# A change to a kernel

A Trainium2 kernel in raw Bass. Each change is traced through the code before it is run; then its result is given, and at the end why.

## The inputs

From the reference program:

~~~python
kernel_name = 'mk_sandwich_d2_jaxref_r8_be8f3e'
~~~

The reference program's inputs, by name, type and shape:

~~~text
L0_attn_x: float32 [4, 1024, 128]
L0_attn_Wqkv: float32 [384, 128]
L0_attn_Wout: float32 [128, 128]
L0_ffn_w_ln1: float32 [128]
L0_ffn_Wq: float32 [128, 1024]
L0_ffn_Wkva: float32 [128, 48]
L0_ffn_Wkvb: float32 [16, 512]
L0_ffn_Wo: float32 [1024, 128]
L0_ffn_w_ln2: float32 [128]
L0_ffn_Wgate: float32 [128, 8]
L0_ffn_expert_bias: float32 [8]
L0_ffn_Wg: float32 [8, 128, 64]
L0_ffn_Wu: float32 [8, 128, 64]
L0_ffn_Wd: float32 [8, 64, 128]
L0_ffn_sWg: float32 [1, 128, 64]
L0_ffn_sWu: float32 [1, 128, 64]
L0_ffn_sWd: float32 [1, 64, 128]
L1_attn_w_qkv: float32 [128, 384]
L1_ffn_U1: float32 [128, 32]
L1_ffn_V1: float32 [32, 512]
L1_ffn_b1: float32 [512]
L1_ffn_U2: float32 [512, 32]
L1_ffn_V2: float32 [32, 128]
L1_ffn_b2: float32 [128]
~~~

## The kernel

This version passes the check below. Parts that the changes do not touch are left out, as marked.

~~~python
from contextlib import ExitStack
import concourse.bass as bass
from concourse import mybir
import numpy as np
P = 128
F32 = mybir.dt.float32
BF16 = mybir.dt.bfloat16
ALU = mybir.AluOpType
ACT = mybir.ActivationFunctionType
AX_X = mybir.AxisListType.X
BATCH, T, C = 4, 1024, 128
TOK = BATCH * T
TILES = TOK // P
CH = 512
CT = CH // P
HALVES = T // CH
# ... lines 17 to 25 left out
BASE = 1
# ... lines 27 to 32 left out
RANK, DFF = 32, 512
# ... lines 34 to 66 left out
def build(nc, ins, consts, out):
    stack = ExitStack()
    with stack:
# ... lines 70 to 72 left out
        def sem(name):
            phase_sems.append(nc.alloc_semaphore(name=name))
            nc.sync.sem_inc(phase_sems[-1], BASE)
            return phase_sems[-1]
# ... lines 77 to 97 left out
        x_res = sb("x_res", [P, TILES, C])
# ... lines 99 to 103 left out
        FOLDED = ("wq_nope", "wkvb_z", "wo_nope")
        TABLES = ("cos_q", "sin_q", "cos_k", "sin_k")
        w_sb = {n: sb("w_" + n, list(a.shape)) for n, a in consts.items() if n not in FOLDED + TABLES}
        wabs = sb("wabs", [C, NQ // 2, 2, LAT, QUAD])
        wout_m = sb("wout_m", [P, 2, C])
        ps = stack.enter_context(nc.psum_tensor("ps", [P, 8, UNIT], F32))
# ... lines 110 to 125 left out
        def work(*shape, dt=F32, parts=P):
            n = int(np.prod(shape))
            words = n if dt == F32 else (n + 1) // 2
            a = area[0:parts, area_at[0]:area_at[0] + words]
            area_at[0] += words
            assert area_at[0] <= 24576
            if dt != F32:
                a = a.bitcast(dt)
            names = "abcde"[:len(shape)]
            if len(shape) > 1:
                a = a.rearrange("p (" + " ".join(names) + ") -> p " + " ".join(names),
                                **{k: v for k, v in zip(names[1:], shape[1:])})
            return a
# ... lines 139 to 145 left out
        with nc.Block() as block:
            @block.sync
            def _(sp):
                sp.dma_start(x_res[:, :, :], ins["x"].rearrange("b (t p) c -> p (b t) c", p=P)).then_inc(ld_w, 16)
                for n, w in w_sb.items():
                    sp.dma_start(w[tuple(slice(None) for _ in w.shape)], consts[n]).then_inc(ld_w, 16)
                sp.wait_ge(ld_w, 16 * (1 + len(w_sb)) + BASE)
# ... lines 153 to 166 left out
            def _(pe):
                pe.wait_ge(ld_w, 16 * (1 + len(w_sb)) + BASE)
# ... lines 169 to 191 left out
        def tiles_of(res, b, u):
            return res[:, bass.ds((b * HALVES + u) * CT, CT), :]
        class Norm:
            def __init__(self, name):
# ... lines 196 to 203 left out
                self.s_out = sem(name + "_out")
            def stats(self, dve, b, u, src):
                dve.wait_ge(self.s_ve, 2 * b + BASE)
                for t in range(CT):
                    i = nc.vector.bn_stats(self.bn[:, u, t, :], src[:, t, :])
                i.then_inc(self.s_bn, 1)
                wait_alone(dve, self.s_bn, 2 * b + u + 1)
                for t in range(CT):
                    i = nc.vector.bn_aggr(self.mv[:, u, t, :], self.bn[:, u, t, :])
                i.then_inc(self.s_mv, 1)
            def inverse(self, pool, b, u):
                wait_alone(pool, self.s_mv, 2 * b + u + 1, (self.s_out, 2 * b))
                nc.gpsimd.tensor_scalar(self.ve[:, u, :], self.mv[:, u, :, 1], EPS, None, ALU.add).then_inc(self.s_ve, 1)
                pool.wait_ge(self.s_ve, 2 * b + u + 1 + BASE)
                nc.gpsimd.tensor_tensor(self.rstd[:, u, :], self.ve[:, u, :], minus_half[:, :], ALU.pow)\
                    .then_inc(self.s_rstd, 1)
            def apply(self, dve, b, u, src, dst):
                dve.wait_ge(self.s_rstd, 2 * b + u + 1 + BASE)
                for t in range(CT):
                    i = nc.vector.tensor_scalar(dst[:, t, :], src[:, t, :], self.mv[:, u, t, 0:1],
                                                self.rstd[:, u, t:t + 1], ALU.subtract, ALU.mult)
                i.then_inc(self.s_out, 1)
        class RootMean:
            def __init__(self, name):
# ... lines 228 to 235 left out
                self.s_out = sem(name + "_out")
            def squares(self, act, b, u, src):
# ... lines 238 to 244 left out
            def inverse(self, pool, b, u):
                wait_alone(pool, self.s_ms, 2 * b + u + 1, (self.s_out, 2 * b))
                nc.gpsimd.tensor_scalar(self.ve[:, u, :], self.ms[:, u, :], EPS, None, ALU.add).then_inc(self.s_ve, 1)
                pool.wait_ge(self.s_ve, 2 * b + u + 1 + BASE)
                nc.gpsimd.tensor_tensor(self.rinv[:, u, :], self.ve[:, u, :], minus_half[:, :], ALU.pow)\
                    .then_inc(self.s_rinv, 1)
            def apply(self, act, b, u, src, dst, dst_free):
                wait_alone(act, self.s_rinv, 2 * b + u + 1, dst_free)
                for t in range(CT):
                    i = nc.scalar.activation(dst[:, t, :], src[:, t, :], ACT.Copy, scale=self.rinv[:, u, t:t + 1])
                i.then_inc(self.s_out, 1)
        def transpose_chunk(bank, src):
# ... lines 257 to 262 stand in the diff
            xn = work(2, CT, C)
            xnT = work(2, CH)
            rest = work(2, 2, CH)
            parts = work(2, 2, 3, CH, dt=BF16)
            v_pad = work(2, CT, HEADS, VW)
            s_pad = sem(name + "_pad")
            s_T = sem(name + "_T")
            s_xT = sem(name + "_xT")
# ... lines 271 to 277 left out
            s_st = [sem(name + f"_st{u}") for u in range(2)]
            with nc.Block() as block:
                @block.vector
                def _(dve):
# ... lines 282 to 284 left out
                    with dve.Fori(0, BATCH) as b:
                        for u in range(2):
                            norm.stats(dve, b, u, tiles_of(x_res, b, u))
                        for u in range(2):
                            dve.wait_ge(s_T, 2 * b + BASE)
                            norm.apply(dve, b, u, tiles_of(x_res, b, u), xn[:, u, :, :])
                        for u in range(2):
# ... lines 292 to 297 left out
                            dve.wait_ge(s_st[u], 16 * 7 * b + BASE)
# ... lines 299 to 312 left out
                def _(pe):
                    with pe.Fori(0, BATCH) as b:
                        for u in range(2):
                            pe.wait_ge(norm.s_out, 2 * b + u + 1 + BASE)
                            pe.wait_ge(s_xT, 2 * b + BASE)
                            transpose_chunk(u, xn[:, u, :, :]).then_inc(s_T, 1)
                        for u in range(2):
                            pe.wait_ge(s_xT, 2 * b + u + 1 + BASE)
# ... lines 321 to 330 left out
                def _(act):
                    with act.Fori(0, BATCH) as b:
                        for u in range(2):
                            act.wait_ge(s_T, 2 * b + u + 1 + BASE)
                            act.wait_ge(s_v, 2 * b + BASE)
                            nc.scalar.activation(xnT[:, u, :], ps[:, u, :], ACT.Copy).then_inc(s_xT, 1)
                        for u in range(2):
                            act.wait_ge(s_st[u], 16 * 7 * b + BASE)
# ... lines 339 to 347 left out
                def _(sp):
                    sp.wait_ge(s_pad, 2 + BASE)
                    with sp.Fori(0, BATCH) as b:
                        for u in range(2):
                            sp.wait_ge(s_vp, 2 * b + u + 1 + BASE)
                            sp.dma_start(
                                v8_d[bass.ds(b * T + u * CH, CH), :].rearrange("(t p) w -> p t w", p=P),
                                v_pad[:, u, :, :, :].rearrange("p t h w -> p t (h w)")).then_inc(s_st[u], 16)
                            sp.wait_ge(s_p3, 4 * b + 2 * u + 2 + BASE)
                            for s, d in enumerate((q8_d, k8_d)):
                                for part in range(3):
                                    sp.dma_start(
                                        d[bass.ds(b * NQ, NQ), :, part, :, :, u * CH:(u + 1) * CH]
                                        .rearrange("n a d h t -> n a (d h) t"),
                                        parts[:, u, s, part, :]).then_inc(s_st[u], 16)
                    for u in range(2):
                        sp.wait_ge(s_st[u], 16 * 7 * BATCH + BASE)
# ... lines 365 to 727 left out
        def finish_heads8(name, wo):
            area_at[0] = 0
            norm = Norm(name + "ln")
# ... lines 731 to 736 left out
            s_T = sem(name + "_T")
# ... lines 738 to 741 left out
            s_y = sem(name + "_y")
            s_yc = sem(name + "_yc")
            s_res = sem(name + "_res")
            s_nr = sem(name + "_nr")
            with nc.Block() as block:
                @block.sync
                def _(sp):
                    with sp.Fori(0, BATCH) as b:
                        for u in range(2):
                            sp.wait_ge(s_T, 4 * 2 * b + BASE)
# ... lines 752 to 755 left out
                def _(pe):
                    pe.sem_inc(s_rd, 0) if False else None
                    with pe.Fori(0, BATCH) as b:
                        for u in range(2):
                            pe.wait_ge(s_ld[u], 16 * (b + 1) + BASE)
                            for t in range(CT):
# ... lines 762 to 765 left out
                                i.then_inc(s_T, 1)
                        if wo is not None:
# ... lines 768 to 771 left out
                            for u in range(2):
# ... lines 773 to 777 left out
                                i.then_inc(s_y, 1)
                @block.scalar
                def _(act):
                    if wo is not None:
                        with act.Fori(0, BATCH) as b:
                            for u in range(2):
                                act.wait_ge(s_T2, 2 * b + u + 1 + BASE)
                                act.wait_ge(s_y, 2 * b + BASE)
                                nc.scalar.activation(onT[:, u, :], ps[:, 2 + u, :], ACT.Copy).then_inc(s_c2, 1)
                            for u in range(2):
                                act.wait_ge(s_y, 2 * b + u + 1 + BASE)
                                act.wait_ge(s_res, 2 * b + BASE)
                                nc.scalar.activation(y[:, u, :, :].rearrange("p a b -> p (a b)"), ps[:, 4 + u, :],
                                                     ACT.Copy).then_inc(s_yc, 1)
# ... lines 792 to 797 left out
                def _(dve):
                    dve.sem_inc(s_on, 2)
                    with dve.Fori(0, BATCH) as b:
                        for u in range(2):
                            if wo is not None:
                                dve.wait_ge(s_T2, 2 * b + BASE)
                            else:
                                dve.wait_ge(norm.s_out, 2 * b + BASE)
                            for t in range(CT):
                                dve.wait_ge(s_T, 8 * b + 4 * u + t + 1 + BASE)
# ... lines 808 to 820 left out
                        for u in range(2):
                            src = (y if wo is not None else on)[:, u, :, :]
                            norm.apply(dve, b, u, src, src)
                            dve.wait_ge(norm.s_out, 2 * b + u + 1 + BASE)
                            nc.vector.tensor_tensor(tiles_of(x_res, b, u), tiles_of(x_res, b, u), src, ALU.add)\
                                .then_inc(s_res, 1)
        def project_latent():
            name = "pl"
            area_at[0] = 0
            norm = Norm(name + "ln")
            rms = RootMean(name + "rm")
            xr = work(2, CT, C)
            xrT = work(2, CH)
            JOBS = 7
# ... lines 835 to 837 left out
            rest = work(JOBS, CH)
# ... lines 839 to 845 left out
            s_T = sem(name + "_T")
            s_xT = sem(name + "_xT")
# ... lines 848 to 857 left out
            s_st = [sem(f"{name}_st{j}") for j in range(JOBS)]
            tab = {True: ("cos_k", "sin_k"), False: ("cos_q", "sin_q")}
            def job(b, u, j):
                return b * 2 * JOBS + u * JOBS + j, (u * JOBS + j) % 2, (MD if j == 6 else P), j not in (4, 5)
            def stores(j):
                return 6 if j == JOBS - 1 else 3
# ... lines 864 to 879 stand in the diff
            with nc.Block() as block:
                @block.vector
                def _(dve):
                    nc.vector.memset(v_pad, 0.0).then_inc(s_pad, 1)
                    dve.wait_ge(s_pad, 1 + BASE)
                    nc.vector.memset(v_pad[:, :, :, LAT:LAT + 1], 1.0).then_inc(s_pad, 1)
                    dve.sem_inc(s_cs, 2)
                    dve.wait_ge(s_tab, 16 * len(TABLES) + BASE)
                    def statistics(b, u):
                        norm.stats(dve, b, u, tiles_of(x_res, b, u))
                    def apply(b, u):
                        dve.wait_ge(rms.s_out, 2 * b + BASE)
                        dve.wait_ge(s_xst[u], 16 * b + BASE)
                        norm.apply(dve, b, u, tiles_of(x_res, b, u), xx[:, u, :, :])
# ... lines 894 to 898 left out
                    def jobs(b, u, ahead):
                        dve.wait_ge(s_v, 2 * b + u + 1 + BASE)
                        dve.wait_ge(s_vst[u], 16 * b + BASE)
                        nc.vector.tensor_copy(v_pad[:, u, :, 0:LAT],
                                              ps[:, 2 + u, 0:CT * LAT].rearrange("p (t r) -> p t r", t=CT))\
                            .then_inc(s_vp, 1)
                        for j in range(JOBS):
                            n, r, rows, rot = job(b, u, j)
                            dve.wait_ge(s_mm, n + 1 + JOBS + BASE)
                            if rot:
                                dve.wait_ge(s_val, n + BASE)
                                cs, sn = tab[j == 6]
                                nc.vector.tensor_tensor(t_cos[0:rows, r, :], ps[0:rows, 4 + 2 * r, :],
                                                        table[cs][:, u * CH:(u + 1) * CH], ALU.mult)
                                nc.vector.tensor_tensor(t_sin[0:rows, r, :], ps[0:rows, 5 + 2 * r, :],
                                                        table[sn][:, u * CH:(u + 1) * CH], ALU.mult)\
                                    .then_inc(s_cs, 1)
                            else:
                                dve.wait_ge(s_r1, n + 1 + BASE)
                                nc.vector.tensor_copy(val[:, j, :], ps[:, 4 + 2 * r, :]).then_inc(s_cs, 1)
# ... lines 919 to 925 stand in the diff
                    run_chunks(dve, jobs, (statistics, apply), drain)
                @block.gpsimd
                def _(pool):
                    pool.sem_inc(rms.s_go, 1)
                    pool.sem_inc(s_val, 1)
                    pool.sem_inc(s_r1, JOBS)
                    def first_rest(b, u, j):
# ... lines 933 to 935 left out
                        nc.gpsimd.tensor_tensor(rest[0:rows, j, :], val[0:rows, j, :],
                                                parts[0:rows, j, 0, :], ALU.subtract).then_inc(s_r1, 1)
                    def jobs(b, u, ahead):
                        for j in range(JOBS):
                            n, r, rows, rot = job(b, u, j)
                            if rot:
                                wait_alone(pool, s_cs, n + 1 + 2, (s_r1, n + 1))
                                nc.gpsimd.tensor_tensor(val[0:rows, j, :], t_cos[0:rows, r, :],
                                                        t_sin[0:rows, r, :], ALU.add).then_inc(s_val, 1)
                            else:
                                pool.wait_ge(s_cs, n + 1 + 2 + BASE)
                                pool.wait_ge(s_val, n + 1 + BASE)
                                pool.sem_inc(s_val, 1)
                            old = behind(u, j, 1)
# ... lines 950 to 956 stand in the diff
                @block.tensor
                def _(pe):
                    pe.sem_inc(s_mm, JOBS)
                    def turn(b, u):
                        pe.wait_ge(rms.s_out, 2 * b + u + 1 + BASE)
                        pe.wait_ge(s_xT, 2 * b + BASE)
                        transpose_chunk(u, xr[:, u, :, :]).then_inc(s_T, 1)
                    def jobs(b, u, ahead):
                        pe.wait_ge(s_xT, 2 * b + u + 1 + BASE)
                        pe.wait_ge(s_vp, 2 * b + BASE)
                        for t in range(CT):
                            i = nc.tensor.matmul(ps[:, 2 + u, t * LAT:(t + 1) * LAT],
                                                 xrT[:, u, t * P:(t + 1) * P], w_sb["wkva"][:, 0:LAT],
                                                 start=True, stop=True)
                        i.then_inc(s_v, 1)
                        for j in range(JOBS):
                            n, r, rows, rot = job(b, u, j)
                            pe.wait_ge(s_cs, n + 1 + BASE)
                            if j < 4:
                                wa, wb = w_sb["wq_rope"][:, j, :], w_sb["wq_rope_sw"][:, j, :]
                            elif j < 6:
                                wa = wabs[:, j - 4, :, :, :].rearrange("p a b c -> p (a b c)")
                            else:
                                wa, wb = w_sb["wkva"][:, :], w_sb["wkva_sw"][:, :]
                            i = nc.tensor.matmul(ps[0:rows, 4 + 2 * r, :], wa, xrT[:, u, :], start=True, stop=True)
                            if rot:
                                i = nc.tensor.matmul(ps[0:rows, 5 + 2 * r, :], wb, xrT[:, u, :],
# ... lines 984 to 990 stand in the diff
                        act.wait_ge(norm.s_out, 2 * b + u + 1 + BASE)
                        rms.squares(act, b, u, xx[:, u, :, :])
                    def apply(b, u):
                        rms.apply(act, b, u, xx[:, u, :, :], xr[:, u, :, :], (s_T, 2 * b))
                    def copy_turned(b, u):
                        act.wait_ge(s_T, 2 * b + u + 1 + BASE)
                        act.wait_ge(s_mm, JOBS * (2 * b + u) + BASE)
                        nc.scalar.activation(xrT[:, u, :], ps[:, u, :], ACT.Copy, scale=w_sb["ln1"][:, 0:1])\
                            .then_inc(s_xT, 1)
                    def second_part(b, u, j):
                        n, r, rows, rot = job(b, u, j)
                        act.wait_ge(s_r1, n + 1 + JOBS + BASE)
                        nc.scalar.activation(parts[0:rows, j, 1, :], rest[0:rows, j, :], ACT.Copy)\
                            .then_inc(s_p2, 1)
                    def jobs(b, u, ahead):
                        for j in range(JOBS):
                            n, r, rows, rot = job(b, u, j)
                            act.wait_ge(s_val, n + 2 + BASE)
                            act.wait_ge(s_st[j], 16 * stores(j) * (2 * b + u) + BASE)
                            nc.scalar.activation(parts[0:rows, j, 0, :], val[0:rows, j, :], ACT.Copy)\
                                .then_inc(s_p1, 1)
# ... lines 1012 to 1018 stand in the diff
                    sp.wait_ge(s_pad, 2 + BASE)
                    sp.sem_inc(s_p3, JOBS)
                    for n in TABLES:
                        sp.dma_start(table[n], consts[n]).then_inc(s_tab, 16)
                    def store_xx(b, u):
                        sp.wait_ge(norm.s_out, 2 * b + u + 1 + BASE)
                        sp.dma_start(xx_d[bass.ds(b * T + u * CH, CH), :].rearrange("(t p) c -> p t c", p=P),
                                     xx[:, u, :, :]).then_inc(s_xst[u], 16)
                    def jobs(b, u, ahead):
                        sp.wait_ge(s_vp, 2 * b + u + 1 + BASE)
                        sp.dma_start(vm_d[bass.ds(b * T + u * CH, CH), :].rearrange("(t p) w -> p t w", p=P),
                                     v_pad[:, u, :, :]).then_inc(s_vst[u], 16)
                        tok = slice(u * CH, (u + 1) * CH)
                        for j in range(JOBS):
                            n, r, rows, rot = job(b, u, j)
                            wait_alone(sp, s_p3, n + 1 + JOBS)
                            if j < 4:
                                for part in range(3):
                                    sp.dma_start(qm_d[bass.ds(b * NQ + j, 1), part, LAT:MD, :, tok]
                                                 .rearrange("n r h t -> (n r h) t"),
                                                 parts[:, j, part, :]).then_inc(s_st[j], 16)
                            elif j < 6:
                                for part in range(3):
                                    sp.dma_start(qm_d[bass.ds(b * NQ + 2 * (j - 4), 2), part, 0:LAT, :, tok]
                                                 .rearrange("n r h t -> n (r h) t"),
                                                 parts[:, j, part, :]).then_inc(s_st[j], 16)
                            else:
                                for t in range(6):
                                    sp.dma_start(kterm_d[t // 2][bass.ds(b, 1), (t % 2) * MD:(t % 2 + 1) * MD, tok]
# ... lines 1048 to 1054 stand in the diff
                    for j in range(JOBS):
                        sp.wait_ge(s_st[j], 16 * stores(j) * 2 * BATCH + BASE)
        x2_res = v_buf[:, :, :].rearrange("p a b -> p (a b)").rearrange("p (t c) -> p t c", c=C)
        def finish_latent():
            name = "fl"
            area_at[0] = 0
            oT = work(2, NQ, CH)
            rden = work(2, CT, HEADS)
            on = work(2, CT, 2 * P)
            onT = work(2, 2, CH)
# ... lines 1065 to 1067 left out
            s_T = sem(name + "_T")
# ... lines 1069 to 1072 left out
            s_y = sem(name + "_y")
            s_x2 = sem(name + "_x2")
            with nc.Block() as block:
                @block.sync
                def _(sp):
                    with sp.Fori(0, BATCH) as b:
                        for u in range(2):
                            sp.wait_ge(s_T, 8 * b + BASE)
# ... lines 1081 to 1088 left out
                def _(pe):
                    with pe.Fori(0, BATCH) as b:
                        for u in range(2):
                            pe.wait_ge(s_ld[u], 16 * (b + 1) + BASE)
                            for t in range(CT):
# ... lines 1094 to 1097 left out
                                i.then_inc(s_T, 1)
# ... lines 1099 to 1106 left out
                        for u in range(2):
# ... lines 1108 to 1114 left out
                            i.then_inc(s_y, 1)
                @block.scalar
                def _(act):
                    with act.Fori(0, BATCH) as b:
                        for u in range(2):
                            for half in range(2):
                                act.wait_ge(s_T2, 4 * b + 2 * u + half + 1 + BASE)
                                act.wait_ge(s_y, 2 * b + BASE)
# ... lines 1123 to 1125 left out
                def _(dve):
                    dve.sem_inc(s_on, 2)
                    with dve.Fori(0, BATCH) as b:
                        for u in range(2):
                            dve.wait_ge(s_T2, 4 * b + BASE)
                            for t in range(CT):
                                dve.wait_ge(s_T, 8 * b + 4 * u + t + 1 + BASE)
# ... lines 1133 to 1139 left out
                        for u in range(2):
                            dve.wait_ge(s_y, 2 * b + u + 1 + BASE)
                            dve.wait_ge(s_xx[u], 16 * (b + 1) + BASE)
                            nc.vector.tensor_tensor(
                                tiles_of(x2_res, b, u), ps[:, 6 + u, :].rearrange("p (t c) -> p t c", c=C),
                                xx[:, u, :, :], ALU.add).then_inc(s_x2, 1)
        def experts():
            name = "me"
            area_at[0] = 0
            norm = Norm(name + "ln")
            rms = RootMean(name + "rm")
            GP = PAIRS + 1
# ... lines 1152 to 1161 left out
            hT = work(2, GP, CH)
            ffn = work(2, CT, C)
            s_T = sem(name + "_T")
            s_xT = sem(name + "_xT")
# ... lines 1166 to 1174 left out
            s_h = sem(name + "_h")
# ... lines 1176 to 1178 left out
            s_res = sem(name + "_res")
            GATE = 12
            with nc.Block() as block:
# ... lines 1182 to 1217 left out
                def _(pe):
                    with pe.Fori(0, BATCH) as b:
# ... lines 1220 to 1238 left out
                        for u in range(2):
                            pe.wait_ge(s_cc, 2 * b + u + 1 + BASE)
                            for j in range(GP):
# ... lines 1242 to 1244 left out
                                pe.wait_ge(s_h, n + 1 + BASE)
# ... lines 1246 to 1253 left out
                        for u in range(2):
                            pe.wait_ge(s_hc, PAIRS * (2 * b + u + 1) + BASE)
                            pe.wait_ge(s_h, GP * (2 * b + u + 1) + 2 + BASE)
# ... lines 1257 to 1264 left out
                def _(dve):
                    dve.sem_inc(s_h, 2)
                    def gate(b, u):
                        c = [GATE * (2 * b + u)]
                        def step(i):
                            i.then_inc(s_g, 1)
                            c[0] = c[0] + 1
                            dve.wait_ge(s_g, c[0] + BASE)
# ... lines 1273 to 1300 left out
                        nc.vector.tensor_reduce(red[:, u, :], comb[:, u, :, :], AX_X, ALU.add).then_inc(s_gs, 1)
# ... lines 1302 to 1307 left out
                    with dve.Fori(0, BATCH) as b:
# ... lines 1309 to 1311 left out
                        for u in range(2):
                            dve.wait_ge(s_z, 2 * b + BASE)
                            for j in range(GP):
# ... lines 1315 to 1318 left out
                                nc.vector.tensor_tensor(hT[0:rows, u, j, :], ps[0:rows, 4 + r, :],
                                                        silu[0:rows, r, :], ALU.mult).then_inc(s_h, 1)
                                if j < PAIRS:
                                    dve.wait_ge(s_h, n + 1 + 2 + BASE)
# ... lines 1323 to 1325 left out
                        for u in range(2):
                            dve.wait_ge(s_z, 2 * b + u + 1 + BASE)
                            dve.wait_ge(s_res, 2 * b + BASE)
                            nc.vector.tensor_tensor(ffn[:, u, :, :],
                                                    ps[:, 6 + u, :].rearrange("p (t c) -> p t c", c=C),
                                                    tiles_of(x2_res, b, u), ALU.add).then_inc(s_ff, 1)
                            dve.wait_ge(s_ff, 2 * b + u + 1 + BASE)
                            norm.stats(dve, b, u, ffn[:, u, :, :])
                        for u in range(2):
                            norm.apply(dve, b, u, ffn[:, u, :, :], ffn[:, u, :, :])
                            dve.wait_ge(norm.s_out, 2 * b + u + 1 + BASE)
                            nc.vector.tensor_tensor(tiles_of(x_res, b, u), tiles_of(x_res, b, u), ffn[:, u, :, :],
                                                    ALU.add).then_inc(s_res, 1)
        def low_rank_ffn():
            name = "lf"
            area_at[0] = 0
# ... lines 1342 to 1361 stand in the diff
            s_st = [sem(f"{name}_st{u}") for u in range(2)]
# ... lines 1363 to 1460 stand in the diff
        project_heads8("p0", w_sb["wq0"][:, :], w_sb["wk0"][:, :], w_sb["wv0"][:, :])
        end_phase()
        attention("a0", 8.0 ** -0.5, latent=False, has_max=False, clip=True)
        end_phase()
        finish_heads8("f0", w_sb["wout0"][:, :])
# ... lines 1466 to 1482 left out
def lay_out(inputs):
# ... lines 1484 to 1486 left out
    w0, w1 = a["L0_attn_Wqkv"].T, a["L1_attn_w_qkv"]
# ... lines 1488 to 1500 left out
    wkvb = a["L0_ffn_Wkvb"].reshape(LAT, HEADS, 32)
    z = np.zeros((32, HEADS, P), f)
    for h in range(HEADS):
        z[:, h, (h % 8) * LAT:(h % 8 + 1) * LAT] = wkvb[:, h].T
    c["wkvb_z"] = z
    c["wo_nope"] = a["L0_ffn_Wo"].reshape(HEADS, 64, C)[:, 0:32].transpose(1, 0, 2)
    c["ln1"] = a["L0_ffn_w_ln1"].reshape(C, 1)
    c["ln2"] = a["L0_ffn_w_ln2"].reshape(C, 1)
    c["wgate"] = a["L0_ffn_Wgate"]
    c["bias"] = np.broadcast_to(a["L0_ffn_expert_bias"], (P, EXPERTS))
    c["wg"] = np.concatenate([a["L0_ffn_Wg"], a["L0_ffn_sWg"]]).transpose(1, 0, 2).reshape(C, -1)
    c["wu"] = np.concatenate([a["L0_ffn_Wu"], a["L0_ffn_sWu"]]).transpose(1, 0, 2).reshape(C, -1)
# ... lines 1513 to 1520 stand in the diff
    cos, sin = np.repeat(np.cos(ang), 2, 0), np.repeat(np.sin(ang), 2, 0)
    sin[0::2] = -sin[0::2]
    c["cos_q"], c["sin_q"] = np.repeat(cos, QUAD, 0), np.repeat(sin, QUAD, 0)
    c["cos_k"] = np.concatenate([np.ones((LAT, T), f), cos])
    c["sin_k"] = np.concatenate([np.zeros((LAT, T), f), sin])
    e = np.arange(EXPERTS)
    c["earlier"] = np.broadcast_to((e[None, :] < e[:, None]).astype(f).reshape(-1), (P, EXPERTS * EXPERTS))
    c["spread"] = np.repeat(np.eye(EXPERTS, dtype=f), INNER, axis=1)
    return {k: np.ascontiguousarray(v) for k, v in c.items()}
def kernel(**inputs):
# ... lines 1531 to 1536 left out
    for n, v in lay_out(inputs).items():
        arrays["in_" + n] = v
        consts[n] = nc.dram_tensor("in_" + n, v.shape, F32, kind="ExternalInput").ap()
# ... lines 1540 to 1542 left out
~~~

## The check

Each version is built for the chip and then run in the instruction-level simulator with its race detector on. The run must end, and the outputs must be finite and agree with the reference within bounds. A version can fail by a data race, a semaphore race, a deadlock, NaN or inf, wrong values, a read of memory that it has not written, or a refusal by the build. The simulator fills memory that was never written with NaN and refuses most reads of bytes that still belong to an earlier tile. The race detector takes semaphore waits and drains, with what follows from them, as order. Queue order serves between TensorE's matmuls and transposes, except in the row-tile case below; on another engine it does not order a compute instruction's write after an earlier compute instruction's read, whatever the distance. It also counts as data races, when nothing orders them, two engines on one PSUM bank and 32-partition quadrant, reads included; two matmuls from different row tiles of one tiling mode into one bank and quadrant; and two Pool instructions in which different Q7 cores both read or both write the same 16 partitions, the cores being counted from each operand's start partition. A wait on an engine's compute instruction covers its earlier compute instructions. Most reads of SBUF or PSUM bytes last written under another tensor's name are refused, padding included.

## Change 1, to the kernel above

~~~diff
--- before.py
+++ after.py
@@ -257,6 +257,18 @@
             for t in range(CT):
                 i = nc.tensor.transpose(ps[:, bank, t * P:(t + 1) * P], src[:, t, :], identity[:, :])
             return i
+        def run_chunks(eng, body, front=(), rest=None):
+            for step in front:
+                step(0, 0)
+            with eng.Fori(0, BATCH - 1) as b:
+                body(b, 0, (b, 1))
+                body(b, 1, (b + 1, 0))
+                if rest is not None:
+                    rest(b)
+            body(BATCH - 1, 0, (BATCH - 1, 1))
+            body(BATCH - 1, 1, None)
+            if rest is not None:
+                rest(BATCH - 1)
         def project_heads8(name, wq, wk, wv):
             area_at[0] = 0
             norm = Norm(name + "ln")
@@ -864,16 +876,6 @@
             def behind(u, j, d):
                 at = u * JOBS + j - d
                 return divmod(at, JOBS) if 0 <= at < 2 * JOBS else None
-            def run_chunks(eng, jobs, front, rest):
-                for step in front:
-                    step(0, 0)
-                with eng.Fori(0, BATCH - 1) as b:
-                    jobs(b, 0, (b, 1))
-                    jobs(b, 1, (b + 1, 0))
-                    rest(b)
-                jobs(BATCH - 1, 0, (BATCH - 1, 1))
-                jobs(BATCH - 1, 1, None)
-                rest(BATCH - 1)
             def step_ahead(j, ahead, at):
                 if ahead is not None and j in at:
                     at[j](*ahead)
@@ -919,7 +921,7 @@
                             old = behind(u, j, 3)
                             if old is not None:
                                 third_part(b, *old)
-                            step_ahead(j, ahead, {0: statistics, 2: apply})
+                            step_ahead(j, ahead, {0: statistics, 1: apply})
                     def drain(b):
                         for d in (3, 2, 1):
                             third_part(b, 1, JOBS - d)
@@ -950,7 +952,7 @@
                             if old is not None:
                                 first_rest(b, *old)
                             step_ahead(j, ahead, {0: lambda b, u: norm.inverse(pool, b, u),
-                                                  3: lambda b, u: rms.inverse(pool, b, u)})
+                                                  2: lambda b, u: rms.inverse(pool, b, u)})
                     run_chunks(pool, jobs, (lambda b, u: norm.inverse(pool, b, u),
                                             lambda b, u: rms.inverse(pool, b, u)),
                                lambda b: first_rest(b, 1, JOBS - 1))
@@ -984,7 +986,7 @@
                                                      start=True, stop=True)
                             i.then_inc(s_mm, 1)
                             step_ahead(j, ahead, {5: turn})
-                    run_chunks(pe, jobs, (turn,), lambda b: None)
+                    run_chunks(pe, jobs, (turn,))
                 @block.scalar
                 def _(act):
                     def squares(b, u):
@@ -1012,7 +1014,7 @@
                             old = behind(u, j, 1)
                             if old is not None:
                                 second_part(b, *old)
-                            step_ahead(j, ahead, {2: squares, 4: apply, 5: copy_turned})
+                            step_ahead(j, ahead, {1: squares, 3: apply, 5: copy_turned})
                     run_chunks(act, jobs, (squares, apply, copy_turned), lambda b: second_part(b, 1, JOBS - 1))
                 @block.sync
                 def _(sp):
@@ -1048,7 +1050,7 @@
                                                  .rearrange("n r t -> (n r) t"),
                                                  parts[0:MD, j, KTERM[t], :]).then_inc(s_st[j], 16)
                             step_ahead(j, ahead, {0: store_xx})
-                    run_chunks(sp, jobs, (store_xx,), lambda b: None)
+                    run_chunks(sp, jobs, (store_xx,))
                     for u in range(2):
                         sp.wait_ge(s_vst[u], 16 * BATCH + BASE)
                         sp.wait_ge(s_xst[u], 16 * BATCH + BASE)
@@ -1342,20 +1344,19 @@
             norm = Norm(name + "a")
             norm2 = Norm(name + "b")
             FB = DFF // P
+            w1 = work(DFF)
+            w2 = work(FB, C)
             xn = work(2, CT, C)
             xnT = work(2, CH)
-            pT = work(2, CH)
             hT = work(2, FB, CH)
-            qT = work(2, CH)
             y = work(2, CT, C)
+            h_bank0, y_bank0 = 2, 6
+            s_fold = sem(name + "_fold")
+            s_w = sem(name + "_w")
             s_T = sem(name + "_T")
             s_xT = sem(name + "_xT")
-            s_p = sem(name + "_p")
-            s_pc = sem(name + "_pc")
             s_h = sem(name + "_h")
             s_gl = sem(name + "_gl")
-            s_q = sem(name + "_q")
-            s_qc = sem(name + "_qc")
             s_y = sem(name + "_y")
             s_yb = sem(name + "_yb")
             s_res = sem(name + "_res")
@@ -1363,98 +1364,93 @@
             with nc.Block() as block:
                 @block.vector
                 def _(dve):
-                    with dve.Fori(0, BATCH) as b:
-                        for u in range(2):
-                            norm.stats(dve, b, u, tiles_of(x_res, b, u))
-                        for u in range(2):
-                            dve.wait_ge(s_T, 2 * b + BASE)
-                            norm.apply(dve, b, u, tiles_of(x_res, b, u), xn[:, u, :, :])
-                        for u in range(2):
-                            dve.wait_ge(s_p, 2 * b + u + 1 + BASE)
-                            dve.wait_ge(s_h, 2 * FB * b + BASE)
-                            nc.vector.tensor_copy(pT[0:RANK, u, :], ps[0:RANK, 2, :]).then_inc(s_pc, 1)
-                        for u in range(2):
-                            dve.wait_ge(s_q, 2 * b + u + 1 + BASE)
-                            dve.wait_ge(s_y, 2 * b + BASE)
-                            nc.vector.tensor_copy(qT[0:RANK, u, :], ps[0:RANK, 5, :]).then_inc(s_qc, 1)
-                        for u in range(2):
-                            dve.wait_ge(s_y, 2 * b + u + 1 + BASE)
-                            dve.wait_ge(s_res, 2 * b + BASE)
-                            nc.vector.tensor_tensor(y[:, u, :, :],
-                                                    ps[:, 6 + u, :].rearrange("p (t c) -> p t c", c=C),
-                                                    w_sb["b2"][:, :].unsqueeze(1).to_broadcast([P, CT, C]), ALU.add)\
-                                .then_inc(s_yb, 1)
-                            dve.wait_ge(s_yb, 2 * b + u + 1 + BASE)
-                            norm2.stats(dve, b, u, y[:, u, :, :])
-                        for u in range(2):
-                            norm2.apply(dve, b, u, y[:, u, :, :], y[:, u, :, :])
-                            dve.wait_ge(norm2.s_out, 2 * b + u + 1 + BASE)
-                            nc.vector.tensor_tensor(tiles_of(x_res, b, u), tiles_of(x_res, b, u), y[:, u, :, :],
-                                                    ALU.add).then_inc(s_res, 1)
+                    dve.sem_inc(s_yb, 2)
+                    dve.wait_ge(s_fold, 1 + BASE)
+                    nc.vector.tensor_copy(w1, ps[:, h_bank0, :])
+                    nc.vector.tensor_copy(w2.rearrange("p f c -> p (f c)"), ps[:, h_bank0 + 1, :]).then_inc(s_w, 1)
+                    def front(b, u):
+                        norm.stats(dve, b, u, tiles_of(x_res, b, u))
+                        dve.wait_ge(s_T, 2 * b + BASE)
+                        norm.apply(dve, b, u, tiles_of(x_res, b, u), xn[:, u, :, :])
+                    def body(b, u, ahead):
+                        if not isinstance(b, int):
+                            front(b + 1, u)
+                        dve.wait_ge(s_y, 2 * b + u + 3 + BASE)
+                        dve.wait_ge(s_res, 2 * b + BASE)
+                        nc.vector.tensor_tensor(y[:, u, :, :],
+                                                ps[:, y_bank0 + u, :].rearrange("p (t c) -> p t c", c=C),
+                                                w_sb["b2"][:, :].unsqueeze(1).to_broadcast([P, CT, C]), ALU.add)\
+                            .then_inc(s_yb, 1)
+                        dve.wait_ge(s_yb, 2 * b + u + 3 + BASE)
+                        norm2.stats(dve, b, u, y[:, u, :, :])
+                        norm2.apply(dve, b, u, y[:, u, :, :], y[:, u, :, :])
+                        dve.wait_ge(norm2.s_out, 2 * b + u + 1 + BASE)
+                        nc.vector.tensor_tensor(tiles_of(x_res, b, u), tiles_of(x_res, b, u), y[:, u, :, :],
+                                                ALU.add).then_inc(s_res, 1)
+                    run_chunks(dve, body, (front, lambda b, u: front(0, 1)))
                 @block.gpsimd
                 def _(pool):
-                    with pool.Fori(0, BATCH) as b:
-                        for u in range(2):
-                            norm.inverse(pool, b, u)
-                        for u in range(2):
-                            norm2.inverse(pool, b, u)
+                    def body(b, u, ahead):
+                        if not isinstance(b, int):
+                            norm.inverse(pool, b + 1, u)
+                        norm2.inverse(pool, b, u)
+                    run_chunks(pool, body, (lambda b, u: norm.inverse(pool, 0, 0),
+                                            lambda b, u: norm.inverse(pool, 0, 1)))
                 @block.tensor
                 def _(pe):
-                    with pe.Fori(0, BATCH) as b:
-                        for u in range(2):
-                            pe.wait_ge(norm.s_out, 2 * b + u + 1 + BASE)
-                            pe.wait_ge(s_xT, 2 * b + BASE)
-                            transpose_chunk(u, xn[:, u, :, :]).then_inc(s_T, 1)
-                        for u in range(2):
-                            pe.wait_ge(s_xT, 2 * b + u + 1 + BASE)
-                            pe.wait_ge(s_pc, 2 * b + u + BASE)
-                            nc.tensor.matmul(ps[0:RANK, 2, :], w_sb["u1"][:, :], xnT[:, u, :], start=True, stop=True)\
-                                .then_inc(s_p, 1)
-                        for u in range(2):
-                            pe.wait_ge(s_pc, 2 * b + u + 1 + BASE)
+                    pe.sem_inc(s_h, FB + 1)
+                    pe.sem_inc(s_y, 2)
+                    nc.tensor.matmul(ps[:, h_bank0, :], w_sb["u1t"][:, :], w_sb["v1"][:, :], start=True, stop=True)
+                    for f in range(FB):
+                        i = nc.tensor.matmul(ps[:, h_bank0 + 1, f * C:(f + 1) * C], w_sb["u2t"][:, f * P:(f + 1) * P],
+                                             w_sb["v2"][:, :], start=True, stop=True)
+                    i.then_inc(s_fold, 1)
+                    def turn(b, u):
+                        pe.wait_ge(norm.s_out, 2 * b + u + 1 + BASE)
+                        pe.wait_ge(s_xT, 2 * b + BASE)
+                        transpose_chunk(u, xn[:, u, :, :]).then_inc(s_T, 1)
+                    def body(b, u, ahead):
+                        pe.wait_ge(s_xT, 2 * b + u + 1 + BASE)
+                        for f in range(FB):
+                            pe.wait_ge(s_gl, FB * (2 * b + u) + f + 1 + BASE)
+                            nc.tensor.matmul(ps[:, h_bank0 + f, :], w1[:, f * P:(f + 1) * P], xnT[:, u, :],
+                                             start=True, stop=True).then_inc(s_h, 1)
+                        if ahead is not None:
+                            turn(*ahead)
+                        pe.wait_ge(s_yb, 2 * b + u + 1 + BASE)
+                        pe.wait_ge(s_gl, FB * (2 * b + u + 2) + BASE)
+                        for t in range(CT):
                             for f in range(FB):
-                                n = 2 * FB * b + FB * u + f
-                                pe.wait_ge(s_gl, n + 1 + BASE)
-                                nc.tensor.matmul(ps[:, 3 + f % 2, :], w_sb["v1"][:, f * P:(f + 1) * P],
-                                                 pT[0:RANK, u, :], start=True, stop=True).then_inc(s_h, 1)
-                        for u in range(2):
-                            pe.wait_ge(s_qc, 2 * b + u + BASE)
-                            pe.wait_ge(s_gl, FB * (2 * b + u + 1) + 2 + BASE)
-                            for f in range(FB):
-                                i = nc.tensor.matmul(ps[0:RANK, 5, :], w_sb["u2"][:, f, :], hT[:, u, f, :],
+                                i = nc.tensor.matmul(ps[:, y_bank0 + u, t * P:(t + 1) * P],
+                                                     hT[:, u, f, t * P:(t + 1) * P], w2[:, f, :],
                                                      start=(f == 0), stop=(f == FB - 1))
-                            i.then_inc(s_q, 1)
-                        for u in range(2):
-                            pe.wait_ge(s_qc, 2 * b + u + 1 + BASE)
-                            pe.wait_ge(s_yb, 2 * b + BASE)
-                            for t in range(CT):
-                                i = nc.tensor.matmul(ps[:, 6 + u, t * P:(t + 1) * P],
-                                                     qT[0:RANK, u, t * P:(t + 1) * P], w_sb["v2"][:, :],
-                                                     start=True, stop=True)
-                            i.then_inc(s_y, 1)
+                        i.then_inc(s_y, 1)
+                    pe.wait_ge(s_w, 1 + BASE)
+                    run_chunks(pe, body, (turn,))
                 @block.scalar
                 def _(act):
-                    act.sem_inc(s_gl, 2)
-                    with act.Fori(0, BATCH) as b:
-                        for u in range(2):
-                            act.wait_ge(s_T, 2 * b + u + 1 + BASE)
-                            act.wait_ge(s_p, 2 * b + BASE)
-                            nc.scalar.activation(xnT[:, u, :], ps[:, u, :], ACT.Copy).then_inc(s_xT, 1)
-                        for u in range(2):
-                            act.wait_ge(s_q, 2 * b + BASE)
-                            for f in range(FB):
-                                n = 2 * FB * b + FB * u + f
-                                act.wait_ge(s_h, n + 1 + BASE)
-                                nc.scalar.activation(hT[:, u, f, :], ps[:, 3 + f % 2, :], ACT.Gelu_apprx_tanh,
-                                                     bias=w_sb["b1"][:, f:f + 1]).then_inc(s_gl, 1)
+                    act.sem_inc(s_gl, FB)
+                    def copy_turned(b, u):
+                        act.wait_ge(s_T, 2 * b + u + 1 + BASE)
+                        act.wait_ge(s_h, FB * (2 * b + u) + 1 + BASE)
+                        nc.scalar.activation(xnT[:, u, :], ps[:, u, :], ACT.Copy).then_inc(s_xT, 1)
+                    def body(b, u, ahead):
+                        act.wait_ge(s_y, 2 * b + u + 1 + BASE)
+                        for f in range(FB):
+                            act.wait_ge(s_h, FB * (2 * b + u + 1) + f + 2 + BASE)
+                            nc.scalar.activation(hT[:, u, f, :], ps[:, h_bank0 + f, :], ACT.Gelu_apprx_tanh,
+                                                 bias=w_sb["b1"][:, f:f + 1]).then_inc(s_gl, 1)
+                        if ahead is not None:
+                            copy_turned(*ahead)
+                    run_chunks(act, body, (copy_turned,))
                 @block.sync
                 def _(sp):
-                    with sp.Fori(0, BATCH) as b:
-                        for u in range(2):
-                            sp.wait_ge(s_res, 2 * b + u + 1 + BASE)
-                            sp.dma_start(out.rearrange("b (t p) c -> p (b t) c", p=P)
-                                         [:, bass.ds((b * HALVES + u) * CT, CT), :],
-                                         tiles_of(x_res, b, u)).then_inc(s_st[u], 16)
+                    def body(b, u, ahead):
+                        sp.wait_ge(s_res, 2 * b + u + 1 + BASE)
+                        sp.dma_start(out.rearrange("b (t p) c -> p (b t) c", p=P)
+                                     [:, bass.ds((b * HALVES + u) * CT, CT), :],
+                                     tiles_of(x_res, b, u)).then_inc(s_st[u], 16)
+                    run_chunks(sp, body)
                     for u in range(2):
                         sp.wait_ge(s_st[u], 16 * BATCH + BASE)
         end_phase()
@@ -1513,8 +1509,7 @@
     wd = np.concatenate([a["L0_ffn_Wd"], a["L0_ffn_sWd"]]).reshape(-1, C)
     wd = np.concatenate([wd, np.zeros((INNER, C), f)])
     c["wd"] = wd.reshape(PAIRS + 1, P, C).transpose(1, 0, 2)
-    c["u1"], c["v1"], c["v2"] = a["L1_ffn_U1"], a["L1_ffn_V1"], a["L1_ffn_V2"]
-    c["u2"] = a["L1_ffn_U2"].reshape(DFF // P, P, RANK).transpose(1, 0, 2)
+    c["u1t"], c["v1"], c["u2t"], c["v2"] = a["L1_ffn_U1"].T, a["L1_ffn_V1"], a["L1_ffn_U2"].T, a["L1_ffn_V2"]
     c["b1"] = a["L1_ffn_b1"].reshape(DFF // P, P).T
     c["b2"] = np.broadcast_to(a["L1_ffn_b2"], (P, C))
     ang = np.outer(np.arange(T, dtype=f), f(1.0) / f(100000.0) ** (np.arange(0, 32, 2, dtype=f) / f(32))).T
~~~

### Trace

1. Hunks in order.
 - `run_chunks` moves to build scope, with `front=()` and `rest=None`.
 - project_latent, DVE: `apply` of the next chunk moves from job 2 to job 1. Pool: `rms.inverse` moves from 3 to 2. ACT: `squares` 2→1, `apply` 4→3. PE and SP only drop the empty `rest`.
 - low_rank_ffn: weights are folded on chip into `w1` (U1·V1, [128,512]) and `w2` (U2·V2 by 128-row blocks). Banks: 0-1 transposes, 2-5 h, 6-7 y. Semaphores s_fold and s_w are new; s_p, s_pc, s_q, s_qc go. All five engines become chunk pipelines.
 - lay_out: `u1t`, `u2t` replace `u1`, `u2`; `v1`, `v2` stay.

2. Shapes. U1 is [128,32], so `u1t` is [32,128]; V1 is [32,512]. matmul(lhsT=u1t, rhs=v1) gives U1·V1 = [128,512], one bank of fp32. U2 is [512,32], `u2t` [32,512]; the slice `f*P:(f+1)*P` as lhsT gives U2 block f times V2 [32,128] = [128,128], at columns f*C of bank 3. `start=True` four times on disjoint columns of one bank clears bits, not data, as the Trainium skill's PSUM page says, and nothing accumulates there. `w2` is [128,FB,C], row p, block f = W2[f*128+p]. Correct. `w_sb` is sized from `consts`, so the new names get buffers and loads; whether other code names `u1` or `u2` is not shown, and the removed code held the printed uses.

3. Space in `work`: w1 512 + w2 512 words added, pT 1024 and qT 1024 removed: smaller. SBUF: u1t 512 B and u2t 2048 B against u1 128 B and u2 512 B: about 1.9 KiB more per partition. The total cannot be formed from the printed lines.

4. DVE copies `w1` from bank 2 and `w2` from bank 3 after s_fold≥1+BASE; the increment on the last fold matmul covers the first. Both copies are DVE; `s_w` on the second covers the first. PE waits s_w before `run_chunks`, so h matmuls into banks 2-5 come after the copies. Source bank 3 and destination are both 512 wide.

5. PE loop, counters. Presets: s_h FB+1=5, s_y 2, s_gl 4, s_yb 2. Let c = 2b+u. Those of s_h and s_y are pe.sem_inc instructions on PE, ahead of the matmuls; waits below need values including presets.
 Is a preset ordered with waits? s_h real increments come on the same engine after it and after s_w; the sequence is the old pattern `act.sem_inc(s_gl, 2)`. The old code preset s_gl on ACT and ACT alone increments it; here likewise s_h and s_y on PE, s_yb on DVE. Single incrementer each.

6. Chunk 0. DVE front(0,0): stats waits s_ve≥0; bn_stats, aggr. Pool inverse(0,0): wait_alone s_mv 1. DVE waits s_T≥0, apply → xn[0], s_out=1. Front(0,1): stats; `self.s_ve ≥ 2b`; apply. `wait_ge(s_T, 2b)` fine. PE turn(0,0): s_out≥1, s_xT≥0, transposes into bank 0, s_T=1. ACT copy_turned(0,0): s_T≥1; s_h ≥ 1: preset 5, ok. xnT[0], s_xT=1.
 PE body(0,0): s_xT≥1; s_gl≥f+1: preset 4 for f=0..3; h matmuls make s_h 6..9. turn(0,1): s_out≥2, s_xT≥0, bank 1, s_T=2. s_yb≥1: preset 2. s_gl≥8: needs four gelus.
 ACT body(0,0): s_y≥1 (preset 2); f=0 s_h≥4+0+2=6: first matmul done. f=3: 9. s_gl→8. Then copy_turned(0,1): s_T≥2, s_h≥4*1+1=5: ok. s_xT=2. PE y matmuls, s_y=3. DVE body b=0,u=0 waits s_y≥3. Good.

7. Chunk 1: PE s_xT≥2; s_gl≥5..8: all gelus of chunk 0 done, h banks free. s_h→10..13. turn(1,0): s_out≥3, s_xT≥2. ACT: s_y≥2 (c=1: hT[1] free at start); f: s_h≥4*2+f+2=10+f. Right. Chunk 2: ACT copy_turned(1,0) after body(0,1): s_T≥3, s_h≥4*2+1=9: this is preset 5 + 4, so chunk 0's matmuls have finished reading xnT[0]. Right. Hence 4*c+1 means chunks through c-2 done. ACT body chunk 2: s_y≥3 means chunk 0's y matmuls done, hT[0] free. Right.

8. Bank 0 rewrite: turn(1,0) waits s_xT≥2 (old ACT reads of both banks). turn(1,1) waits s_xT≥2 with bank 1 read at s_xT=2. Good. xn[0] rewrite: DVE front(1,0) in body(0,0): s_T≥2, both turns. Does this stall? turn(0,1) on PE comes after h matmuls of chunk 0, needing s_w, given. It does not depend on DVE body. Fine. front(1,1): s_T≥2, covers transpose of xn[1] of chunk 1. Good.

9. Deadlock for DVE front(1,0) in body(0,0): stats waits s_ve≥2 (both inverses done); reads of mv by earlier apply must be ordered: rewrite of `mv[:,0]` by DVE bn_aggr after DVE apply reads it. On DVE the detector does not take queue order for a compute instruction's write after an earlier compute instruction's read. `stats(1,0)` waits s_ve≥2 and wait_alone(s_bn). Apply(0,0) reading mv[:,0], s_out=1. Is there an order before bn_aggr(1,0)? front(0,1) waited s_T≥0 and s_rstd≥2. In front(1,0), the order is stats first, then the s_T≥2 wait. Stats waits: s_ve≥2, s_bn≥3. s_ve 2 comes from Pool inverse(0,1), whose wait_alone is s_mv 2 and `(s_out, 2*b)`=0. s_mv=2 comes from bn_aggr(0,1), issued after apply(0,0).ering it: a wait on an engine's compute instruction covers its earlier compute instructions, so s_ve=2 covers apply(0,0). For `mv[:,1]`, `wait_alone(dve, self.s_bn, 2 * b + u + 1)` sits before every bn_aggr and waits on a bn_stats issued after the earlier apply. Both slots are ordered. `bn` slots are covered by s_ve≥2b.

10. `rstd` and `ve`: Pool inverse(1,0) waits s_mv≥3 and s_out≥2, after both applies that read `rstd`; inverse(1,1) the same with s_mv≥4. Pool order is norm(b+1,0), norm2(b,0), norm(b+1,1), norm2(b,1), which matches DVE's stats order front(b+1,u), then norm2(b,u). No inversion.

11. Can the pipelines lock?
 - PE body(0,1) turn(1,0) needs s_out=3: DVE front(1,0), before DVE's first s_y wait.
 - PE body(1,0) turn(1,1) needs s_out=4: DVE front(1,1), after DVE body(0,0), which needs s_y=3, chunk 0, already issued.
 - DVE front(2,0) needs s_T≥4: turn(1,1) in PE body(1,0), placed before its y matmuls.
 - PE body(1,1) turn(2,0) needs s_out=5: front(2,0), after DVE body(0,1), which needs s_y=4, chunk 1.
 - Last: turn(3,1) in the peeled body(3,0) needs s_out=8, from front(3,1) in the trip b=2. The peeled DVE body has int b and skips `front`; fronts total 8.
 Every wait looks back to earlier work.

12. y side. PE rewrites bank 6 for chunk 2 after s_yb≥3: preset 2 plus chunk 0's add. The add at chunk 2 rewrites y[0] after s_res≥2, past the residual add. norm2.apply writes y in place after s_rstd, which follows bn_stats' reads. Each y group starts at f=0 and finishes before the next start in that bank, so clearing the bits of finished columns loses nothing. The residual write to x_res(b,u) follows s_y of that chunk, which follows turn's wait on s_out, hence the stats and apply reads.

13. SP: one store per chunk after s_res≥c+1; four stores per u give 64, the final wait.

14. project_latent. Does DVE at job 1 wait on something that now comes later? `apply` needs s_rstd: Pool `norm.inverse` at job 0, which needs DVE's job-0 s_cs and statistics. It needs rms.s_out≥2b: for ahead (b+1,0) that is 2b+2, from ACT apply(b,1) in the previous body. s_xst[u]≥16b is an older store. ACT `squares` at job 1 needs s_out from DVE job 1. Pool `rms.inverse` at job 2 needs those squares; before it Pool needs s_cs of job 2, which DVE gives after its apply. ACT apply at job 3 needs rinv from Pool job 2 and s_T≥2b, from a turn at job 5 of an earlier body. SP's store_xx comes later than DVE job 1 and blocks none of these.

15. Hazards there: the guards travel with the moved calls: xx by rms.s_out and s_xst, xr by (s_T, 2b), rinv by s_out. The bodies of `squares` (its s_go handling) and `third_part` are left out; of the two only the position of `squares` moves.

16. `run_chunks` is defined before its callers; the default `rest` skips the call. Values: U1·V1 folded in fp32 differs from the two-step product only by rounding; b1, the gelu and b2 are unchanged.

17. Weighing: no fault found in the printed lines. The riskiest new access is ACT rewriting xnT[u] while PE may still read it; `act.wait_ge(s_h, FB * (2 * b + u) + 1 + BASE)` closes it, 9 being preset 5 plus chunk 0's four matmuls. What remains is the unprinted SBUF total and the hidden `squares`. The forecast is a pass.

Verdict before the run: it passes the check (chance of passing: 88 in 100).

### Result

The version failed with a semaphore race.

~~~text
SemaphoreRace: Activation (I-25544) waits for semaphore $114 lf_h >= 7, which can be met by SP (I-24986) (incremented it to 6), PE (I-25359) (incremented it to 7) and also by SP (I-24986) (incremented it to 6), PE (I-25359) (incremented it to 7), PE (I-25363) (incremented it to 8), PE (I-25367) (incremented it to 9), PE (I-25371) (incremented it to 10): on hardware the wait may pass after either.
~~~

## Trying a fix

The message says that the wait for `lf_h` >= 7, the gelu wait of chunk 0 at `f = 0` (4 + 0 + 2 + BASE), may be met with different sets of increments. SP's increment, which likely is the BASE from `sem`, brought the count to 6, so `pe.sem_inc(s_h, FB + 1)` had already run. PE's I-25359 made 7 and the next three made 8 to 10. Those three follow I-25359, but nothing orders the first two of them after SP's: without it, 5 plus two matmuls also gives 7. The removed phase had `dve.wait_ge(s_h, 2 * FB * b + BASE)` ahead of these matmuls; the change dropped it and added the preset. A repair must put SP's increment before the preset. Waiting on the incrementing engine does this at the source; `s_y`, `s_gl` and `s_yb` need it too.

~~~diff
--- before.py
+++ after.py
@@ -1365,4 +1365,5 @@
                 @block.vector
                 def _(dve):
+                    dve.wait_ge(s_yb, BASE)
                     dve.sem_inc(s_yb, 2)
                     dve.wait_ge(s_fold, 1 + BASE)
@@ -1399,5 +1400,7 @@
                 @block.tensor
                 def _(pe):
+                    pe.wait_ge(s_h, BASE)
                     pe.sem_inc(s_h, FB + 1)
+                    pe.wait_ge(s_y, BASE)
                     pe.sem_inc(s_y, 2)
                     nc.tensor.matmul(ps[:, h_bank0, :], w_sb["u1t"][:, :], w_sb["v1"][:, :], start=True, stop=True)
@@ -1430,4 +1433,5 @@
                 @block.scalar
                 def _(act):
+                    act.wait_ge(s_gl, BASE)
                     act.sem_inc(s_gl, FB)
                     def copy_turned(b, u):
~~~

Each new wait can be met only by SP's BASE increment, because the engine's own preset comes after it. Every later increment of the four semaphores then follows SP's, so the uncounted ones follow the counted ones. No count changes, and SP's increments are likely issued before its block waits on anything, so no deadlock is expected. The remaining risk is a second fault further into the rewritten pipeline that the first message hid. A pass is likely. Chance of passing: 85 in 100.

The patched version passed the check.

The run confirms that the four waits end the race and bring no deadlock; the patched version was not run on a chip. They add real order, so they cure the fault and keep the change; the presets now wait for SP. "`s_gl` and `s_yb` need it too" is false of `s_yb`: `dve.wait_ge(s_res, 2 * b + BASE)` already puts DVE's adds after SP's increment. `s_gl` needs no wait of its own either once `pe.wait_ge(s_y, BASE)` stands: SP raises `s_gl` before `s_y`, and each gelu follows an h matmul behind that wait. Nor "must" SP's increment come before the preset: for the reported wait it is enough that it comes before the first h matmul. No hunk was tested alone.

## Why change 1 failed

The rule, from the message and the settled reading of a wait: an increment that a wait did not count, and that could stand in for one that it counted, is safe only when it is ordered after the wait or after the increments that the wait counted. At the reported wait the later h matmuls are the uncounted ones, and nothing orders the second matmul after SP's increment, for which it can stand in. The waits on `s_h` and `s_gl` ahead of that second matmul can pass on presets alone, so they prove nothing of SP.

Before the change, DVE's wait on `s_h` needed SP's increment, and the copy behind it raised `s_pc`, for which PE waited ahead of the h matmuls. In the failing version `pe.wait_ge(s_w, 1 + BASE)` does need SP's increment of `s_w`, but `s_w` was created before `s_h`, so it covers nothing later. The same holds of `norm.s_out` and `s_xT`, for which PE waits next.

On a chip (not run) the old order looks harmless: presets give at most 6, so 7 always includes the first matmul, and a late `BASE` only delays. This rests on the code's arithmetic.

The trace in hindsight. Step 5 went wrong: "Single incrementer each." It asked whether the presets are ordered with the waits, then compared only the engines named in low_rank_ffn. `nc.sync.sem_inc(phase_sems[-1], BASE)` is printed and makes SP an incrementer of every semaphore that `sem` creates. Steps 6 and 7 then dropped `BASE` from both sides, which hides that a preset or a further matmul can stand in for SP's increment.

Step 5 also leaned on "the old pattern", although `s_h` had no preset in the passing kernel, and the trace did not list the DVE wait that went with the `pT` copy. Listing the creation order, `s_fold`, `s_w`, `s_T`, `s_xT`, `s_h`, against PE's first waits would have shown the gap that the patched version closes. Step 17 ranked a buffer reuse as the main risk instead, and its forecast of a pass was false.

To carry over. When a change presets a semaphore that another engine also initialises, find what orders that initial increment ahead of the later increments that could stand in for it, or what orders those after the wait. Where one engine initialises all semaphores in creation order, check that the semaphore of a wait that is to cover others is not created before them.
